# A change to a kernel

A Trainium2 kernel in raw Bass. Each change is traced through the code before it is run; then its result is given, and at the end why.

## The inputs

From the reference program:

~~~python
kernel_name = 'mk_adaln_ffn_d1_seqx_r2_b56b73'
~~~

The reference program's inputs, by name, type and shape:

~~~text
x: float32 [16, 512, 512]
fside_Bx1x1024x16_0: float32 [16, 1, 512, 16]
cond_1024: float32 [16, 512]
L0_cond_W: float32 [512, 512]
L0_cond_fc_bias: float32 [512]
L0_ffn_w_router: float32 [512, 16]
L0_ffn_b_router: float32 [16]
L0_ffn_w1: float32 [2048, 512]
L0_ffn_b1: float32 [2048]
L0_ffn_w2: float32 [512, 2048]
L0_ffn_b2: float32 [512]
~~~

## The kernel

This version passes the check below. Parts that the changes do not touch are left out, as marked.

~~~python
from contextlib import ExitStack
import concourse.bass as bass
from concourse import mybir
P = 128
NB = 16
NTOK = 512
D = 512
NE = 16
KC = D // P
TOPK = 4
ROWS = NB * NTOK
TILE = 512
FULL = (ROWS * TOPK - NE * (TILE - 1) + TILE - 1) // TILE
HALF = TILE // 2
HALVES = (ROWS * TOPK - FULL * TILE + NE * (HALF - 1)) // HALF
NTILE = FULL + (HALVES + 1) // 2
SLOTS = 4 * NB
LAG = 30
RING = 12
LRING = RING * TILE
LREG = LRING + TILE // 2
W = D + 16
RANK = 16
SUM = 256
NSUM = ROWS // SUM
ZP = 6 * RANK
ZB = ZP + 2
WARM = 48
PRE = 46
LATE = 36
MORE = 39, 43, 55
FOUR = 42
EARLY = 12
AHEAD = EARLY + 8
REST = 256
REST_TABLE = 512
PACED = SLOTS + 13
ALU = mybir.AluOpType
ACT = mybir.ActivationFunctionType
AX = mybir.AxisListType
F32 = mybir.dt.float32
F32R = mybir.dt.float32r
BF16 = mybir.dt.bfloat16
I32 = mybir.dt.int32
LOWRANK_SCALE = 1.0 / (512 * 16)
HI, LO = 0, 1
def unlocked_by(j):
    return (j + 19) // 4 - 1 if j < FULL else NB
def chunks(j):
    return 2 if j == NTILE - 1 and HALVES % 2 == 1 else 4
def experts(j):
    return 1 if j < FULL else chunks(j) // 2
def x_buffer(s):
    return s if s < 4 else s % 2
def x_in(s):
    return 16 if s < 4 else 16 * ((s - 4) // 2 + 2)
def row_buffer(b):
    return b % 3 if b < 6 else b % 2
def rows_sent(b):
    return 64 * sum(row_buffer(i) == row_buffer(b) for i in range(b + 1))
def rows_before(b):
    return max((i for i in range(b) if row_buffer(i) == row_buffer(b)), default=None)
def result_buffers():
    used, at = [], {}
# ... lines 65 to 69 left out
RESULT_BUFFER = result_buffers()
def result_buffer(j):
    return RESULT_BUFFER[j]
def results_sent(j):
    return 16 * sum(chunks(i) for i in range(j + 1) if result_buffer(i) == result_buffer(j))
def results_before(j):
    return max((i for i in range(j) if result_buffer(i) == result_buffer(j)), default=None)
def turn_counts():
    batch, tile, n, taken, bank = {}, {}, 0, [], []
# ... lines 79 to 96 left out
    bank = [n % 2 if n < first else (n - first + 2) % 3 if n < 4 * FOUR else n % 4 for n in range(count)]
    return bank, last_users(bank)
TURN_BATCH, TURN_TILE, TAKEN, TURN_BANK, TURN_USER = turn_counts()
RESULT_BANK, RESULT_USER = result_banks()
# ... lines 101 to 104 left out
def adaln_ffn(nc, xT, xrow, fvT, fuT, cond, fc, wT, wrT, br, w1T, b1T, w2T, b2R, outT):
    with ExitStack() as ctx:
        def sb(name, shape, dt):
            return ctx.enter_context(nc.sbuf_tensor(name, shape, dt))
        def sem(name):
            return ctx.enter_context(nc.semaphore(name))
        xg = nc.dram_tensor("xg", (LREG * NE, W), F32, kind="Internal").ap()
        yt = nc.dram_tensor("yt", (ROWS * TOPK, D), F32, kind="Internal").ap()
        table = nc.dram_tensor("table", (P, 8), I32, kind="Internal").ap()
        gbd = nc.dram_tensor("gbd", (NB, D), F32, kind="Internal").ap()
# ... lines 115 to 131 left out
        upper = sb("upper", [P, P], BF16)
        ones = sb("ones", [P, P], BF16)
        base = sb("base", [P, NE], BF16)
# ... lines 135 to 150 left out
        lim = sb("lim", [P, NE], F32)
        ix = sb("ix", [P, 3, 4, TOPK], I32)
        thr = sb("thr", [NE, NE], F32)
        cmp = sb("cmp", [NE, NE], F32)
        small = sb("small", [NE, 12], F32)
        tpair = sb("tpair", [NE, 2], BF16)
        tpos = sb("tpos", [NE, 1], I32)
        tval = sb("tval", [NE, 2, 4], I32)
        hval = sb("hval", [NE, 2, 4], I32)
        thalf = sb("thalf", [NE, 2], I32)
        hoff = sb("hoff", [NE, 2], F32)
        tzero = sb("tzero", [P, 2, 4], I32)
        tabi = sb("tabi", [P, 2, 2, 4], I32)
# ... lines 164 to 171 left out
        lay = [ctx.enter_context(nc.psum_tensor(f"lay{c}", [P, 512], F32)) for c in range(2)]
        trn = [ctx.enter_context(nc.psum_tensor(f"trn{c}", [P, 512], F32)) for c in range(2)]
        hid = ctx.enter_context(nc.psum_tensor("hid", [P, 512], F32))
        rps = ctx.enter_context(nc.psum_tensor("rps", [P, 512], F32))
        yps = [ctx.enter_context(nc.psum_tensor(f"yps{c}", [P, 512], F32)) for c in range(2)]
        turned = [trn[0], trn[1], lay[0]]
        second_out = [yps[0], yps[1], lay[1], rps]
        over, slot, stop8 = lexp, lsub, top
        fcr = ys[0:NE, 0, 0, :]
        gb = ys[0:NE, 0, 1, :]
        wst = gr[:, 0, :, 0:D]
        spare, ebase, cnt, fold, fnew, isnew, tover, tdif, twice, tsec, tnum, tskip = (
            small[:, n:n + 1] for n in range(12))
        lgT = fu[:, :]
        gs = stx[:, 2:4, :].rearrange("p n d -> p (n d)").rearrange("p (k t) -> p k t", k=KC)
        wls = w2l[:, 0:8, :].rearrange("p (k h) d -> p k h d", h=2)
        uw = w2l[0:ZB, 12, :]
        zs = w2l[0:ZB, 13, :]
        vw = w2l[:, 14, 0:KC * 6 * RANK].rearrange("p (k a h r) -> p k a h r", k=KC, a=3, h=2)
        w2h = xs[:, :, :, :, :].rearrange("p n k h t -> p (n k h) t")
# ... lines 192 to 201 left out
               + [grow[:, n, 2 * m:2 * m + 2, 0:D] for n in range(2) for m in range(2)]
               + [gr[:, n, 2 * m:2 * m + 2, 0:D] for n in range(2) for m in range(2)]
               + [w1f[:, 2 * m:2 * m + 2, :] for m in range(8)])
        gri = gr[:, :, :, :].bitcast(I32)
        s_w = [sem(f"s_w_{k}") for k in range(KC)]
        s_x = [sem(f"s_x_{n}") for n in range(4)]
        s_fv, s_fu, s_c, s_br, s_gb, s_ws, s_t0, s_tb, s_pad, s_b2 = (
            sem(n) for n in ("s_fv", "s_fu", "s_c", "s_br", "s_gb", "s_ws", "s_t0", "s_tb", "s_pad", "s_b2"))
        s_sc = [[sem(f"s_sc_{n}_{q}") for q in range(4)] for n in range(3)]
        s_y = [sem(f"s_y_{n}") for n in range(5)]
        s_yin = [sem(f"s_yin_{n}") for n in range(len(yin))]
        s_xr = [sem(f"s_xr_{n}") for n in range(len(xin))]
        s_out = [sem(f"s_out_{n}") for n in range(4)]
        s_last = [sem(f"s_last_{n}") for n in range(2)]
        s_gr = [sem(f"s_gr_{n}") for n in range(2)]
        g_z, g_id, g_up, g_tok, g_k, g_s, g_pace = (
            sem(n) for n in ("g_z", "g_id", "g_up", "g_tok", "g_k", "g_s", "g_pace"))
        p_z, p_w, p_r, p_lt, p_rk, p_cnt, p_pos, p_tn, p_f1, p_y = (
            sem(n) for n in ("p_z", "p_w", "p_r", "p_lt", "p_rk", "p_cnt", "p_pos", "p_tn", "p_f1", "p_y"))
        a_wh, a_xh, a_v, a_u, a_z, a_gel, a_exp, a_tn, a_hv, a_hh, a_w1, a_w2, a_p2, a_one, a_y = (
            sem(n) for n in ("a_wh", "a_xh", "a_v", "a_u", "a_z", "a_gel", "a_exp", "a_tn", "a_hv", "a_hh",
                             "a_w1", "a_w2", "a_p2", "a_one", "a_y"))
        v_c, v_gb, v_wl, v_xl, v_v, v_u, v_z, v_tn, v_id, v_lg, v_k, v_sub, v_keep, v_ms = (
            sem(n) for n in ("v_c", "v_gb", "v_wl", "v_xl", "v_v", "v_u", "v_z", "v_tn", "v_id", "v_lg",
                             "v_k", "v_sub", "v_keep", "v_ms"))
        v_sv, v_macc, v_ix, v_ta, v_tb, v_hl, v_w1, v_w2, v_p2, v_y, v_one, v_cnt, v_sum = (
            sem(n) for n in ("v_sv", "v_macc", "v_ix", "v_ta", "v_tb", "v_hl", "v_w1", "v_w2", "v_p2", "v_y", "v_one", "v_cnt", "v_sum"))
        block = ctx.enter_context(nc.Block())
        @block.sync
        def _(sp):
            def load_x(s):
                if s >= 4:
                    sp.wait_ge(v_xl, s - 3 if s < 6 else s - 1)
                sp.dma_start(stx[:, x_buffer(s), :], xT[s]).then_inc(s_x[x_buffer(s)], 16)
            def load_v(b):
                if b > 0:
                    sp.wait_ge(v_v, b)
                sp.dma_start(fv[:, :, :], fvT[b]).then_inc(s_fv, 16)
            def load_u(b):
                if b > 0:
# ... lines 242 to 249 left out
            for k in range(KC):
                sp.dma_start(wst[:, k, :], wT[k]).then_inc(s_w[k], 16)
            sp.dma_start(fu[0:ZP, :], fuT[0]).then_inc(s_fu, 16)
            load_v(1)
            sp.wait_ge(s_gb, 16)
            sp.dma_start(fu[ZP:ZB, :], gbd[0:1, :].broadcast_to([2, D])).then_inc(s_fu, 16)
            load_x(4)
            load_x(5)
            sp.wait_ge(v_c, 2)
            for dst, src in ((brc[0:NE, :], br), (wrz[:, :, 0:NE], wrT), (b1c[:, :], b1T)):
                sp.dma_start(dst, src).then_inc(s_br, 16)
            sp.wait_ge(g_z, 5)
            sp.dma_start(table, tzero[:, :, :].rearrange("p h f -> p (h f)")).then_inc(s_t0, 16)
            r = [sp.alloc_register(f"r_sp{n}") for n in range(4)]
            def load_tile(j):
                b = unlocked_by(j)
                if j >= FULL:
                    sp.wait_ge(s_tb, 16 * (NB + 2))
                    b = NB - 1
                else:
                    sp.wait_ge(s_tb, 16 * (b + 1))
                n, size = (experts(j), HALF) if j >= FULL else (1, TILE)
                at = []
                for h in range(n):
                    sp.reg_load(r[2 * (j % 2) + h], table[j:j + 1, 4 * h + 1:4 * h + 2])
                    at.append(sp.snap(r[2 * (j % 2) + h], min_val=0, max_val=LREG * NE - size))
                for i in range(b + 1):
                    if i + 3 > b or i == 5:
                        for q in range(4):
                            sp.wait_ge(s_sc[row_buffer(i)][q], rows_sent(i))
                if j >= FULL:
                    sp.wait_ge(s_pad, 16 * NE)
                if j < 2:
                    sp.wait_ge(v_wl, KC)
                else:
                    sp.wait_ge(p_tn, TURN_TILE[j - 2, 3] + 1)
                    sp.wait_ge(v_id, j - 1)
                    sp.wait_ge(v_w1, per_half(j - 2))
                for h in range(n):
                    sp.dma_start(gr[:, j % 2, size // P * h:size // P * (h + 1), :], xg[bass.DynSlice(at[h], size), :].rearrange(
                        "(p c) d -> p c d", p=P)).then_inc(s_gr[j % 2], 16)
                sp.dma_start(tabi[:, j % 2, :, :].rearrange("p h f -> p (h f)"),
                             table[j:j + 1, :].broadcast_to([P, 8])).then_inc(s_gr[j % 2], 16)
# ... lines 293 to 301 left out
            for s in range(LAG + NTILE):
# ... lines 303 to 310 left out
                if 2 <= s < 2 + NE:
                    sp.dma_start(w1f[:, s - 2, :], w1T[s - 2]).then_inc(s_ws, 16)
                    sp.dma_start(w2f[:, s - 2, :], w2T[s - 2]).then_inc(s_ws, 16)
                if LAG <= s < LAG + 3 * NE and (s - LAG) % 3 == 0:
                    e = (s - LAG) // 3
                    sp.dma_start(xg[e * LREG:e * LREG + HALF, :],
                                 xrow.rearrange("r d -> (r d)")[0:HALF * W].rearrange("(r d) -> r d", d=W)
                                 ).then_inc(s_pad, 16)
                if j in (-4, -2):
                    load_tile(j // 2 + 2)
                if 2 <= j + 2 < NTILE:
                    load_tile(j + 2)
                if s == SLOTS + 16:
                    sp.wait_ge(p_tn, TURN_BATCH[SLOTS - 1] + 1)
                    sp.wait_ge(v_ix, NB)
                    sp.wait_ge(v_p2, NE)
                    sp.wait_ge(v_w2, PRE)
                    sp.wait_ge(p_lt, NB)
                    sp.wait_ge(v_u, NB)
                    sp.dma_start(b2f[:, :], b2R).then_inc(s_b2, 16)
                if s == SLOTS + 16 + 8:
                    for n in (3, 4):
# ... lines 333 to 335 left out
            for n, j in enumerate((NTILE - 2, NTILE - 1)):
                sp.wait_ge(p_tn, TURN_TILE[j, chunks(j) - 1] + 1)
                sp.wait_ge(v_id, j + 1)
                for m in range(2):
# ... lines 340 to 373 left out
        def _(pool):
# ... lines 375 to 377 left out
            pool.memset(tzero[:, :, 0:2], 0).then_inc(g_z, 1)
            pool.memset(tzero[:, :, 2:4], HALF).then_inc(g_z, 1)
            pool.wait_ge(g_z, 5)
            pool.affine_select(out=idf[:, :], in_=idf[:, :], compare_op=ALU.not_equal, fill=1.0, base=0,
                               pattern=[[-1, P]], channel_multiplier=1).then_inc(g_id, 1)
            pool.affine_select(out=upper[:, :], in_=upper[:, :], compare_op=ALU.is_ge, fill=1.0, base=0,
                               pattern=[[-1, P]], channel_multiplier=1).then_inc(g_up, 1)
            for p, each, first in ((0, LRING, 0), (32, HALF, HALF), (64, 0, 1)):
                pool.wait_ge(g_up, 1 + p // 32)
                pool.iota(base[p:p + 1, :], [[each, NE]], base=first, channel_multiplier=0,
                          allow_small_or_imprecise_dtypes=True).then_inc(g_up, 1)
            pool.wait_ge(g_up, 4)
            pool.iota(tokid[:, :], [[TOPK * P, SLOTS]], base=0, channel_multiplier=TOPK).then_inc(g_tok, 1)
            pool.iota(thr[:, :], [[TILE, NE]], base=TILE, channel_multiplier=0,
                      allow_small_or_imprecise_dtypes=True).then_inc(g_k, 1)
            pool.iota(spare[:, :], [[0, 1]], base=96, channel_multiplier=1,
                      allow_small_or_imprecise_dtypes=True).then_inc(g_k, 1)
            pool.iota(ebase[:, :], [[0, 1]], base=HALF, channel_multiplier=LREG,
                      allow_small_or_imprecise_dtypes=True).then_inc(g_k, 1)
            for values in (tval, hval):
                pool.iota(values[:, :, 0], [[0, 2]], base=0, channel_multiplier=1).then_inc(g_k, 1)
                pool.memset(values[:, :, 1:4], 0).then_inc(g_k, 1)
            pool.iota(twice[:, :], [[0, 1]], base=2 * 96, channel_multiplier=2,
                      allow_small_or_imprecise_dtypes=True).then_inc(g_k, 1)
            pool.iota(hoff[:, :], [[HALF, 2]], base=0, channel_multiplier=0,
                      allow_small_or_imprecise_dtypes=True).then_inc(g_k, 1)
            pool.iota(lim[:, :], [[LREG, NE]], base=LREG, channel_multiplier=0,
                      allow_small_or_imprecise_dtypes=True).then_inc(g_k, 1)
            pool.iota(order[:, :], [[1, 2]], base=0, channel_multiplier=2).then_inc(g_k, 1)
            pool.memset(sumk[:, :], 0.0).then_inc(g_s, 1)
            for k in range(KC):
# ... lines 409 to 412 left out
            def rest(s, n):
                if paced[0] > 0:
                    pool.wait_ge(g_pace, paced[0])
                idle = w2l[:, NE - 1, 0:n].bitcast(F32) if s < SLOTS + 7 else rep[:, :, :].rearrange("p q e -> p (q e)")
                pool.memset(idle, 0.0).then_inc(g_pace, 1)
                paced[0] += 1
            def stop():
                pool.memset(pace[:, :], 0.0).then_inc(g_pace, 1)
                paced[0] += 1
                pool.wait_ge(g_pace, paced[0])
            def place_rows(b, q):
                pool.wait_ge(v_ix, b + 1)
                j = 4 * (b - RING + 3) - 1
                if j >= 0:
                    pool.wait_ge(s_gr[j % 2], 32 * (j // 2 + 1))
                    pool.wait_ge(s_gr[1 - j % 2], 32 * ((j - 1) // 2 + 1))
                for k in range(TOPK):
                    pool.indirect_dma_start(
                        out=xg, out_offset=bass.IndirectOffsetOnAxis(ap=ix[:, row_buffer(b), q, k:k + 1], axis=0),
                        in_=grows[row_buffer(b)][:, q, :], in_offset=None).then_inc(s_sc[row_buffer(b)][q], 16)
                    rest(4 * b + q + 7, REST)
            def place_tiles(n):
                pool.wait_ge(v_tb, n + 1)
                if n == 0:
                    pool.wait_ge(s_t0, 16)
                else:
                    pool.wait_ge(s_tb, 16 * n)
                if n < NB:
                    pool.indirect_dma_start(out=table, out_offset=bass.IndirectOffsetOnAxis(ap=tpos[:, 0:1], axis=0),
                                            in_=tval[:, :, :].rearrange("e h f -> e (h f)"),
                                            in_offset=None).then_inc(s_tb, 16)
                    rest(4 * n + 8 if n < NB - 1 else SLOTS + 5, REST_TABLE)
                    return
                for h in range(2):
                    pool.indirect_dma_start(out=table.rearrange("r (h f) -> (r h) f", h=2),
                                            out_offset=bass.IndirectOffsetOnAxis(ap=thalf[:, h:h + 1], axis=0),
                                            in_=hval[:, h, :], in_offset=None).then_inc(s_tb, 16)
                    rest(SLOTS + 8, REST)
            def send(j, c):
                if c % 2 == 0:
                    pool.wait_ge(a_y, 2 * j + c // 2 + 1)
                else:
                    pool.wait_ge(v_y, 2 * j + c // 2 + 1)
                pool.indirect_dma_start(
                    out=yt, out_offset=bass.IndirectOffsetOnAxis(ap=ids[:, j % 8, c:c + 1], axis=0),
                    in_=yss[result_buffer(j)][:, c, :], in_offset=None, bounds_check=ROWS * TOPK - 1,
                    oob_is_err=False).then_inc(s_y[result_buffer(j)], 16)
                if j + LAG + 2 < PACED:
                    rest(j + LAG + 2, REST)
                elif c == 1:
                    stop()
            for s in range(LAG + NTILE + 2):
# ... lines 465 to 468 left out
                    place_rows((s - 7) // 4, (s - 7) % 4)
                if 0 <= j < NTILE:
                    for c in range(chunks(j)):
                        send(j, c)
                if 0 <= s - 7 < SLOTS and not first:
                    place_rows((s - 7) // 4, (s - 7) % 4)
                if q == 0 and 2 <= b <= NB:
                    place_tiles(b - 2)
                if s == 4 * (NB + 1) + 1:
                    place_tiles(NB - 1)
                if s == 4 * (NB + 1) + 4:
                    place_tiles(NB)
        @block.scalar
        def _(act):
            r = [act.alloc_register(f"r_act{n}") for n in range(6)]
            def split_w(k):
                act.wait_ge(s_w[k], 16)
                act.activation(wls[:, k, HI, :], wst[:, k, :], ACT.Copy).then_inc(a_wh, 1)
            def split_x(s):
                b, q = divmod(s, 4)
                act.wait_ge(s_x[x_buffer(s)], x_in(s))
                if b >= 2:
                    act.wait_ge(p_w, 4 * (b - 1))
                act.activation(xs[:, b % 2, :, HI, q * P:(q + 1) * P],
                               stx[:, x_buffer(s), :].rearrange("p (k t) -> p k t", k=KC), ACT.Copy).then_inc(a_xh, 1)
            def split_v(b):
                act.wait_ge(s_fv, 16 * (b + 1))
                if b > 0:
                    act.wait_ge(p_z, b)
# ... lines 498 to 504 left out
            def split_z(b):
                act.wait_ge(p_z, b + 1)
                if b > 0:
                    act.wait_ge(p_w, 4 * b)
                act.activation(zs[0:ZP, :], hid[0:ZP, :], ACT.Copy, scale=LOWRANK_SCALE).then_inc(a_z, 1)
# ... lines 510 to 561 left out
            def split_w2(j, e):
                if j > 0:
                    act.wait_ge(p_y, 4 * j)
                act.activation(w2c[:, HI, :], w2f[:, bass.DynSlice(e, 1), :].rearrange("p a d -> p (a d)"),
                               ACT.Copy).then_inc(a_w2, 1)
# ... lines 567 to 647 left out
        def _(dve):
            chain = [0]
            def step(ins):
                chain[0] += 1
                ins.then_inc(v_k, 1)
                dve.wait_ge(v_k, chain[0])
# ... lines 654 to 663 left out
            def split_x(s):
                b, q = divmod(s, 4)
                cols = slice(q * P, (q + 1) * P)
                dve.wait_ge(a_xh, s + 1)
                dve.tensor_tensor(xs[:, b % 2, :, LO, cols], stx[:, x_buffer(s), :].rearrange("p (k t) -> p k t", k=KC),
                                  xs[:, b % 2, :, HI, cols].bitcast(F32), ALU.subtract).then_inc(v_xl, 1)
# ... lines 670 to 677 left out
            def split_z(b):
                dve.wait_ge(a_z, b + 1)
                dve.scalar_tensor_tensor(zs[32:64, :], hid[32:64, :], LOWRANK_SCALE, zs[32:64, :].bitcast(F32),
                                         ALU.mult, ALU.subtract).then_inc(v_z, 1)
# ... lines 682 to 711 left out
            def choose(b):
                lgs = rps[:, 256:256 + 4 * NE].rearrange("p (q e) -> p q e", q=4)
                dve.wait_ge(p_lt, b + 1)
                step(dve.tensor_reduce(lmax[:, :], lgs, AX.X, ALU.max))
                dve.tensor_tensor(lsub[:, :, :], lgs, lmax[:, :].unsqueeze(2).broadcast_to([P, 4, NE]),
                                  ALU.subtract).then_inc(v_sub, 1)
            def choose_rest(b):
                dve.wait_ge(a_exp, b + 1)
                step(dve.tensor_reduce(lsum[:, :], lexp[:, :, :], AX.X, ALU.add))
                step(dve.reciprocal(lrec[:, :], lsum[:, :]))
                step(dve.tensor_tensor(prob[:, :, 0:NE], lexp[:, :, :],
                                       lrec[:, :].unsqueeze(2).broadcast_to([P, 4, NE]), ALU.mult))
                four(lambda q: dve.max(top[:, q, :], prob[:, q, 0:NE]))
                step(dve.memset(top[:, :, TOPK:8], -1.0))
                four(lambda q: dve.match_replace(rep[:, q, :], top[:, q, :], prob[:, q, :], -2.0))
                if b > 0:
                    dve.wait_ge(p_rk, b)
                dve.tensor_scalar(keep[:, :, :], rep[:, :, 0:NE], -1.5, None, ALU.is_lt).then_inc(v_keep, 1)
                dve.wait_ge(v_keep, b + 1)
                dve.tensor_reduce(msum[:, :], keep[:, :, :].rearrange("p q e -> p e q"), AX.X,
                                  ALU.add).then_inc(v_ms, 1)
            def place(b):
                dve.wait_ge(p_rk, b + 1)
                at = rps[:, 384:384 + 4 * NE].rearrange("p (q e) -> p q e", q=4)
                if b == 0:
                    dve.wait_ge(g_k, 11)
                step(dve.tensor_tensor(over[:, :, :], at, lim[:, :].unsqueeze(1).broadcast_to([P, 4, NE]), ALU.is_gt))
                dve.scalar_tensor_tensor(slot[:, :, :], over[:, :, :], -float(LRING), at,
                                         ALU.mult, ALU.add).then_inc(v_sv, 1)
                dve.wait_ge(v_sv, b + 1)
                step(dve.tensor_tensor(slot[:, :, :], slot[:, :, :], keep[:, :, :], ALU.mult))
                dve.wait_ge(v_ms, b + 1)
                dve.tensor_tensor(macc[:, :], macc[:, :], msum[:, :], ALU.add).then_inc(v_macc, 1)
                four(lambda q: dve.max(stop8[:, q, :], slot[:, q, :]))
                if b == 0:
                    dve.wait_ge(g_tok, 1)
                if rows_before(b) is not None:
                    for q in range(4):
                        dve.wait_ge(s_sc[row_buffer(b)][q], rows_sent(rows_before(b)))
                step(dve.tensor_copy(growis[row_buffer(b)][:, :, D], tokid[:, 4 * b:4 * b + 4]))
                step(dve.tensor_scalar(growis[row_buffer(b)][:, :, D + 1:D + 4], stop8[:, :, 0:TOPK - 1], -1.0, None, ALU.add))
                dve.tensor_scalar(ix[:, row_buffer(b), :, :], stop8[:, :, 0:TOPK], -1.0, None, ALU.add).then_inc(v_ix, 1)
            def full_tiles(b):
                dve.wait_ge(p_cnt, b + 1)
                dve.tensor_copy(cnt[:, :], rps[0:NE, 450:451]).then_inc(v_cnt, 1)
                dve.wait_ge(v_cnt, b + 1)
                step(dve.tensor_scalar(cmp[:, :], thr[:, :], cnt[:, 0:1], None, ALU.is_le))
                step(dve.tensor_reduce(fnew[:, :], cmp[:, :], AX.X, ALU.add))
                step(dve.tensor_tensor(isnew[:, :], fnew[:, :], fold[:, :], ALU.subtract))
                step(dve.tensor_copy(tpair[:, 0:1], fold[:, :]))
                dve.tensor_copy(tpair[:, 1:2], isnew[:, :]).then_inc(v_ta, 1)
            def partial_tiles():
                step(dve.scalar_tensor_tensor(cnt[:, :], fold[:, :], -float(TILE), cnt[:, :], ALU.mult, ALU.add))
                step(dve.tensor_scalar(isnew[:, :], cnt[:, :], 0.5, None, ALU.is_gt))
                step(dve.tensor_scalar(tsec[:, :], cnt[:, :], HALF + 0.5, None, ALU.is_gt))
                step(dve.tensor_tensor(tnum[:, :], isnew[:, :], tsec[:, :], ALU.add))
                step(dve.tensor_scalar(tpair[:, 0:1], fold[:, :], 2.0, None, ALU.mult))
                dve.tensor_copy(tpair[:, 1:2], tnum[:, :]).then_inc(v_ta, 1)
            def list_ends(n):
                if n == 0:
                    dve.wait_ge(g_k, 11)
                elif n < NB:
                    dve.wait_ge(s_tb, 16 * n)
                step(dve.tensor_scalar(tover[:, :], fold[:, :], RING - 0.5, -float(LRING), ALU.is_gt, ALU.mult))
                step(dve.scalar_tensor_tensor(tover[:, :], fold[:, :], float(TILE), tover[:, :], ALU.mult, ALU.add))
                step(dve.tensor_tensor(tover[:, :], tover[:, :], ebase[:, :], ALU.add))
            def tile_rows(n):
                dve.wait_ge(p_pos, n + 1)
                list_ends(n)
                step(dve.tensor_tensor(tdif[:, :], rps[0:NE, 452:453], spare[:, :], ALU.subtract))
                step(dve.scalar_tensor_tensor(tpos[:, :], tdif[:, :], isnew[:, 0:1], spare[:, :], ALU.mult, ALU.add))
                step(dve.tensor_tensor(tval[:, :, 1], tover[:, 0:1].broadcast_to([NE, 2]), hoff[:, :], ALU.add))
                step(dve.tensor_scalar(tval[:, :, 3], tover[:, 0:1].broadcast_to([NE, 2]), float(TILE - 1), None, ALU.add))
                dve.tensor_copy(fold[:, :], fnew[:, :]).then_inc(v_tb, 1)
                dve.wait_ge(v_tb, n + 1)
            def half_rows():
                dve.wait_ge(p_pos, NB + 1)
                list_ends(NB)
                step(dve.tensor_tensor(tdif[:, :], rps[0:NE, 452:453], twice[:, :], ALU.subtract))
                step(dve.scalar_tensor_tensor(thalf[:, 0:1], tdif[:, :], isnew[:, 0:1], twice[:, :], ALU.mult, ALU.add))
                step(dve.scalar_tensor_tensor(tdif[:, :], tdif[:, :], tsec[:, 0:1], twice[:, :], ALU.mult, ALU.add))
                step(dve.tensor_scalar(thalf[:, 1:2], tdif[:, :], 1.0, None, ALU.add))
                step(dve.scalar_tensor_tensor(tskip[:, :], tnum[:, :], float(HALF), cnt[:, :], ALU.mult, ALU.subtract))
                step(dve.tensor_copy(hval[:, 0, 2:3], tskip[:, :]))
                step(dve.tensor_tensor(tskip[:, :], tover[:, :], tskip[:, :], ALU.subtract))
                step(dve.tensor_tensor(tover[:, :], tover[:, :], cnt[:, :], ALU.add))
                step(dve.tensor_copy(hval[:, 0, 1:2], tskip[:, :]))
                step(dve.tensor_scalar(hval[:, 0, 3:4], tskip[:, :], float(HALF - 1), None, ALU.add))
                step(dve.tensor_scalar(hval[:, 1, 1:2], tover[:, :], -float(HALF), None, ALU.add))
                dve.tensor_scalar(hval[:, 1, 3:4], tover[:, :], -1.0, None, ALU.add).then_inc(v_tb, 1)
            def split_w1(j, h):
                if j == 0:
                    dve.wait_ge(s_ws, 32 * NE)
                dve.wait_ge(s_gr[j % 2], rows_in(j))
                dve.reg_load(r[2 * (j % 3) + h], tabi[0:1, j % 2, h, 0:1])
                e = dve.snap(r[2 * (j % 3) + h], min_val=0, max_val=NE - 1)
                dve.wait_ge(a_w1, per_half(j - 1) + h + 1)
                dve.tensor_tensor(w1x[h][:, LO, :], w1f[:, bass.DynSlice(e, 1), :].rearrange("p a d -> p (a d)"),
                                  w1x[h][:, HI, :].bitcast(F32), ALU.subtract).then_inc(v_w1, 1)
                return e
            def presplit_w2(e):
                dve.wait_ge(p_w, SLOTS)
                dve.wait_ge(a_p2, e + 1)
                if e == NE - 1:
                    dve.wait_ge(g_pace, 4 * SLOTS + 4 * (SLOTS + 5 - LAG) + NB)
                dve.tensor_tensor(w2l[:, e, :], w2f[:, e, :], w2h[:, e, :].bitcast(F32), ALU.subtract).then_inc(v_p2, 1)
            def split_w2(j, e):
                dve.wait_ge(a_w2, j + 1)
                dve.tensor_tensor(w2c[:, LO, :], w2f[:, bass.DynSlice(e, 1), :].rearrange("p a d -> p (a d)"),
                                  w2c[:, HI, :].bitcast(F32), ALU.subtract).then_inc(v_w2, 1)
            def hidden(j):
                dve.wait_ge(a_hh, j + 1)
                n = chunks(j) * P
                dve.tensor_tensor(hl[:, 0:n], hv[:, 0:n], hh[:, 0:n].bitcast(F32), ALU.subtract).then_inc(v_hl, 1)
            def result(j, c):
                dve.wait_ge(p_y, 4 * j + c + 1)
                if results_before(j) is not None:
                    dve.wait_ge(s_y[result_buffer(j)], results_sent(results_before(j)))
# ... lines 830 to 891 left out
            for s in range(LAG + NTILE + 1):
                b, q = divmod(s, 4)
                j = s - LAG
                if q == 0 and 1 <= b < NB:
                    split_z(b)
                if s == KC + 1 or q == 2 and 2 <= b <= NB:
                    choose(b - 1)
                if s + 4 < SLOTS:
                    split_x(s + 4)
                if q == 1 and b + 1 < NB:
                    split_v(b + 1)
                if s == 1:
                    dve.wait_ge(s_br, 48)
                if 0 <= j - 1 < PRE:
                    split_w2(j - 1, expert[j - 1][0])
                if s == SLOTS + 3:
                    place(NB - 1)
                if 0 <= j + 1 < NTILE and j != 0:
                    take_ids(j + 1)
                if s == KC + 1 or q == 2 and 2 <= b <= NB:
                    choose_rest(b - 1)
                    if s == KC + 1:
                        place(0)
                if q == 3 and 1 <= b < NB:
                    full_tiles(b - 1)
                if q == 0 and 2 <= b <= NB:
                    tile_rows(b - 2)
                if s == 4 * (NB + 1):
                    full_tiles(NB - 1)
                if s == 4 * (NB + 1) + 1:
                    tile_rows(NB - 1)
                if s == 4 * (NB + 1) + 2:
                    partial_tiles()
                if s == 4 * (NB + 1) + 3:
                    half_rows()
                if s == KC or q == 1 and 2 <= b <= NB:
                    logits(b - 1)
                if j == 0:
                    take_ids(j + 1)
# ... lines 931 to 967 left out
        def _(pe):
# ... lines 969 to 1003 left out
            def turn_batch(s):
# ... lines 1005 to 1008 left out
                for k in range(KC):
                    last = pe.transpose(turned[TURN_BANK[n]][:, k * P:(k + 1) * P], grows[row_buffer(b)][:, q, k * P:(k + 1) * P],
                                        idf[:, :])
                last.then_inc(p_tn, 1)
            def router(s):
                b, half = divmod(s // 2, 2)
                pe.wait_ge(a_tn, TURN_BATCH[s] + 1)
                if s == 1:
                    pe.wait_ge(s_br, 48)
                if b > 0:
                    pe.wait_ge(v_sv, b)
                if b > 0 and half == 1:
                    pe.wait_ge(v_tb, b)
                for k in range(KC):
                    last = pe.matmul(rps[2 * NE * k:2 * NE * (k + 1), half * 256:(half + 1) * 256], wrz[:, k, :],
                                     gs[:, k, :], start=True, stop=True)
                last.then_inc(p_r, 1)
            def turn_logits(b):
                pe.wait_ge(v_lg, b + 1)
                pe.wait_ge(g_s, KC + 1)
                for q in range(4):
                    last = pe.matmul(rps[:, 256 + q * NE:256 + (q + 1) * NE], lgT[:, q * P:(q + 1) * P], sumk[:, :],
                                     start=True, stop=True)
                last.then_inc(p_lt, 1)
            def ranks(b):
                pe.wait_ge(v_keep, b + 1)
                pe.wait_ge(g_up, 4)
                if b > 0:
                    pe.wait_ge(v_macc, b)
                o = rps[:, 384:384 + 4 * NE].rearrange("p (q e) -> p q e", q=4)
                pe.matmul(o, upper[:, :], keep[:, :, :], start=True, stop=False)
                for q in range(3):
                    pe.matmul(o[:, q + 1:4, :], ones[:, :], keep[:, q:q + 1, :].broadcast_to([P, 3 - q, NE]),
                              start=False, stop=False)
                pe.matmul(o, ones[:, :], macc[:, :].unsqueeze(1).broadcast_to([P, 4, NE]), start=False, stop=False)
                pe.matmul(o, ones[:, :], base[:, :].unsqueeze(1).broadcast_to([P, 4, NE]),
                          start=False, stop=True).then_inc(p_rk, 1)
            def counts(b):
                pe.wait_ge(v_macc, b + 1)
                pe.matmul(rps[0:NE, 450:451], macc[:, :], ones[:, 0:1], start=True, stop=True).then_inc(p_cnt, 1)
            def positions(n):
                pe.wait_ge(v_ta, n + 1)
                if n > 0:
                    pe.wait_ge(v_tb, n)
                pe.matmul(rps[0:NE, 452:453], ones[0:NE, 0:NE], tpair[:, 0:1], start=True, stop=False)
                pe.matmul(rps[0:NE, 452:453], upper[0:NE, 0:NE], tpair[:, 1:2], start=False,
                          stop=True).then_inc(p_pos, 1)
            r = [pe.alloc_register(f"r_pe{n}") for n in range(6)]
            expert = {}
            def turn_tile(j, c):
                if c == 0:
                    pe.wait_ge(s_gr[j % 2], rows_in(j))
                    if j >= PRE:
                        expert[j] = []
                        for h in range(experts(j)):
                            pe.reg_load(r[2 * (j % 3) + h], tabi[0:1, j % 2, h, 0:1])
                            expert[j].append(pe.snap(r[2 * (j % 3) + h], min_val=0, max_val=NE - 1))
                n = TURN_TILE[j, c]
                if TURN_BANK[n] == 2:
                    pe.wait_ge(a_gel, SLOTS)
                wait_taken(n)
                for k in range(KC):
                    last = pe.transpose(turned[TURN_BANK[n]][:, k * P:(k + 1) * P], gr[:, j % 2, c, k * P:(k + 1) * P],
                                        idf[:, :])
                last.then_inc(p_tn, 1)
# ... lines 1074 to 1121 left out
            for s in range(LAG + NTILE + 1):
# ... lines 1123 to 1155 left out
                    counts(NB - 1)
                if s == 4 * (NB + 1):
                    positions(NB - 1)
                if s == 4 * (NB + 1) + 2:
                    positions(NB)
                if q == 1 and 2 <= b <= NB:
                    turn_logits(b - 1)
                if q == 2 and 2 <= b <= NB:
                    ranks(b - 1)
def kernel(**inputs):
    import numpy as _np
    import concourse.bacc as _bacc
    from concourse import mybir as _mybir
    from concourse.bass_utils import run_bass_kernel_spmd as _run
    a = {k: _np.asarray(v) for k, v in inputs.items()}
    def lay(v):
        return _np.ascontiguousarray(v)
    f = a["fside_Bx1x1024x16_0"][:, 0]
    arrays = {
        "xT": lay(a["x"].reshape(64, 128, 4, 128).transpose(0, 3, 2, 1).reshape(64, 128, 512)),
        "xrow": lay(a["x"].reshape(8192, 512)),
        "fvT": lay(f.reshape(16, 4, 128, 16).transpose(0, 2, 1, 3)),
        "fuT": lay(_np.broadcast_to(f.transpose(0, 2, 1)[:, None], (16, 6, 16, 512)).reshape(16, 96, 512)),
        "cond": lay(a["cond_1024"].reshape(16, 512)),
        "fc": lay(_np.broadcast_to(a["L0_cond_fc_bias"].reshape(1, 512), (16, 512))),
        "wT": lay(a["L0_cond_W"].transpose(1, 0).reshape(4, 128, 512)),
        "wrT": lay(a["L0_ffn_w_router"].reshape(4, 128, 16).transpose(1, 0, 2)),
        "br": lay(a["L0_ffn_b_router"].reshape(16, 1)),
        "w1T": lay(a["L0_ffn_w1"].reshape(16, 128, 4, 128).transpose(0, 3, 2, 1).reshape(16, 128, 512)),
        "b1T": lay(a["L0_ffn_b1"].reshape(16, 128).transpose(1, 0)),
        "w2T": lay(a["L0_ffn_w2"].transpose(1, 0).reshape(16, 128, 512)),
        "b2R": lay(_np.broadcast_to(a["L0_ffn_b2"].reshape(1, 512), (128, 512))),
    }
    nc = _bacc.Bacc("TRN2", target_bir_lowering=False, num_devices=1, dynamic_dma_scratch_size=2048)
    args = [nc.dram_tensor(n, v.shape, _mybir.dt.from_np(v.dtype), kind="ExternalInput").ap()
            for n, v in arrays.items()]
    args.append(nc.dram_tensor("outT", (8192, 512), _mybir.dt.float32, kind="ExternalOutput").ap())
    adaln_ffn(nc, *args)
    r = _run(nc, [arrays], core_ids=[0])
    return _np.ascontiguousarray(r.results[0]["outT"].reshape(16, 512, 512))
~~~

## The check

Each version is built for the chip and then run in the instruction-level simulator with its race detector on. The run must end, and the outputs must be finite and agree with the reference within bounds. A version can fail by a data race, a semaphore race, a deadlock, NaN or inf, wrong values, a read of memory that it has not written, or a refusal by the build. The simulator fills memory that was never written with NaN and refuses most reads of bytes that still belong to an earlier tile. The race detector takes semaphore waits and drains, with what follows from them, as order. Queue order serves between TensorE's matmuls and transposes, except in the row-tile case below; on another engine it does not order a compute instruction's write after an earlier compute instruction's read, whatever the distance. It also counts as data races, when nothing orders them, two engines on one PSUM bank and 32-partition quadrant, reads included; two matmuls from different row tiles of one tiling mode into one bank and quadrant; and two Pool instructions in which different Q7 cores both read or both write the same 16 partitions, the cores being counted from each operand's start partition. A wait on an engine's compute instruction covers its earlier compute instructions. Most reads of SBUF or PSUM bytes last written under another tensor's name are refused, padding included.

## Change 1, to the kernel above

~~~diff
--- before.py
+++ after.py
@@ -33,7 +33,6 @@
 EARLY = 12
 AHEAD = EARLY + 8
 REST = 256
-REST_TABLE = 512
 PACED = SLOTS + 13
 ALU = mybir.AluOpType
 ACT = mybir.ActivationFunctionType
@@ -154,7 +153,7 @@
         cmp = sb("cmp", [NE, NE], F32)
         small = sb("small", [NE, 12], F32)
         tpair = sb("tpair", [NE, 2], BF16)
-        tpos = sb("tpos", [NE, 1], I32)
+        tbase = sb("tbase", [NE, 1], I32)
         tval = sb("tval", [NE, 2, 4], I32)
         hval = sb("hval", [NE, 2, 4], I32)
         thalf = sb("thalf", [NE, 2], I32)
@@ -180,8 +179,9 @@
         fcr = ys[0:NE, 0, 0, :]
         gb = ys[0:NE, 0, 1, :]
         wst = gr[:, 0, :, 0:D]
-        spare, ebase, cnt, fold, fnew, isnew, tover, tdif, twice, tsec, tnum, tskip = (
+        _, ebase, cnt, fold, fnew, isnew, tover, tdif, twice, tsec, tnum, tskip = (
             small[:, n:n + 1] for n in range(12))
+        onehot = cmp[:, 0:NE // 2].bitcast(BF16)
         lgT = fu[:, :]
         gs = stx[:, 2:4, :].rearrange("p n d -> p (n d)").rearrange("p (k t) -> p k t", k=KC)
         wls = w2l[:, 0:8, :].rearrange("p (k h) d -> p k h d", h=2)
@@ -216,16 +216,16 @@
         s_gr = [sem(f"s_gr_{n}") for n in range(2)]
         g_z, g_id, g_up, g_tok, g_k, g_s, g_pace = (
             sem(n) for n in ("g_z", "g_id", "g_up", "g_tok", "g_k", "g_s", "g_pace"))
-        p_z, p_w, p_r, p_lt, p_rk, p_cnt, p_pos, p_tn, p_f1, p_y = (
-            sem(n) for n in ("p_z", "p_w", "p_r", "p_lt", "p_rk", "p_cnt", "p_pos", "p_tn", "p_f1", "p_y"))
+        p_z, p_w, p_r, p_lt, p_rk, p_cnt, p_pos, p_tn, p_f1, p_y, p_tab = (
+            sem(n) for n in ("p_z", "p_w", "p_r", "p_lt", "p_rk", "p_cnt", "p_pos", "p_tn", "p_f1", "p_y", "p_tab"))
         a_wh, a_xh, a_v, a_u, a_z, a_gel, a_exp, a_tn, a_hv, a_hh, a_w1, a_w2, a_p2, a_one, a_y = (
             sem(n) for n in ("a_wh", "a_xh", "a_v", "a_u", "a_z", "a_gel", "a_exp", "a_tn", "a_hv", "a_hh",
                              "a_w1", "a_w2", "a_p2", "a_one", "a_y"))
         v_c, v_gb, v_wl, v_xl, v_v, v_u, v_z, v_tn, v_id, v_lg, v_k, v_sub, v_keep, v_ms = (
             sem(n) for n in ("v_c", "v_gb", "v_wl", "v_xl", "v_v", "v_u", "v_z", "v_tn", "v_id", "v_lg",
                              "v_k", "v_sub", "v_keep", "v_ms"))
-        v_sv, v_macc, v_ix, v_ta, v_tb, v_hl, v_w1, v_w2, v_p2, v_y, v_one, v_cnt, v_sum = (
-            sem(n) for n in ("v_sv", "v_macc", "v_ix", "v_ta", "v_tb", "v_hl", "v_w1", "v_w2", "v_p2", "v_y", "v_one", "v_cnt", "v_sum"))
+        v_sv, v_macc, v_ix, v_ta, v_tb, v_hl, v_w1, v_w2, v_p2, v_y, v_one, v_cnt, v_sum, v_tab = (
+            sem(n) for n in ("v_sv", "v_macc", "v_ix", "v_ta", "v_tb", "v_hl", "v_w1", "v_w2", "v_p2", "v_y", "v_one", "v_cnt", "v_sum", "v_tab"))
         block = ctx.enter_context(nc.Block())
         @block.sync
         def _(sp):
@@ -261,6 +261,16 @@
             sp.wait_ge(g_z, 5)
             sp.dma_start(table, tzero[:, :, :].rearrange("p h f -> p (h f)")).then_inc(s_t0, 16)
             r = [sp.alloc_register(f"r_sp{n}") for n in range(4)]
+            r_tab = sp.alloc_register("r_tab")
+            def store_tiles(n):
+                sp.wait_ge(v_tab, n + 1)
+                if n == 0:
+                    sp.wait_ge(s_t0, 16)
+                else:
+                    sp.wait_ge(s_tb, 16 * n)
+                sp.reg_load(r_tab, tbase[0:1, 0:1])
+                at = sp.snap(r_tab, min_val=0, max_val=P - NE)
+                sp.dma_start(table[bass.DynSlice(at, NE), :], tval[:, :, :].rearrange("e h f -> e (h f)")).then_inc(s_tb, 16)
             def load_tile(j):
                 b = unlocked_by(j)
                 if j >= FULL:
@@ -320,6 +330,8 @@
                     load_tile(j // 2 + 2)
                 if 2 <= j + 2 < NTILE:
                     load_tile(j + 2)
+                if q == 2 and 2 <= b <= NB + 1:
+                    store_tiles(b - 2)
                 if s == SLOTS + 16:
                     sp.wait_ge(p_tn, TURN_BATCH[SLOTS - 1] + 1)
                     sp.wait_ge(v_ix, NB)
@@ -390,8 +402,6 @@
             pool.iota(tokid[:, :], [[TOPK * P, SLOTS]], base=0, channel_multiplier=TOPK).then_inc(g_tok, 1)
             pool.iota(thr[:, :], [[TILE, NE]], base=TILE, channel_multiplier=0,
                       allow_small_or_imprecise_dtypes=True).then_inc(g_k, 1)
-            pool.iota(spare[:, :], [[0, 1]], base=96, channel_multiplier=1,
-                      allow_small_or_imprecise_dtypes=True).then_inc(g_k, 1)
             pool.iota(ebase[:, :], [[0, 1]], base=HALF, channel_multiplier=LREG,
                       allow_small_or_imprecise_dtypes=True).then_inc(g_k, 1)
             for values in (tval, hval):
@@ -431,18 +441,9 @@
                         out=xg, out_offset=bass.IndirectOffsetOnAxis(ap=ix[:, row_buffer(b), q, k:k + 1], axis=0),
                         in_=grows[row_buffer(b)][:, q, :], in_offset=None).then_inc(s_sc[row_buffer(b)][q], 16)
                     rest(4 * b + q + 7, REST)
-            def place_tiles(n):
-                pool.wait_ge(v_tb, n + 1)
-                if n == 0:
-                    pool.wait_ge(s_t0, 16)
-                else:
-                    pool.wait_ge(s_tb, 16 * n)
-                if n < NB:
-                    pool.indirect_dma_start(out=table, out_offset=bass.IndirectOffsetOnAxis(ap=tpos[:, 0:1], axis=0),
-                                            in_=tval[:, :, :].rearrange("e h f -> e (h f)"),
-                                            in_offset=None).then_inc(s_tb, 16)
-                    rest(4 * n + 8 if n < NB - 1 else SLOTS + 5, REST_TABLE)
-                    return
+            def place_halves():
+                pool.wait_ge(v_tb, NB + 1)
+                pool.wait_ge(s_tb, 16 * NB)
                 for h in range(2):
                     pool.indirect_dma_start(out=table.rearrange("r (h f) -> (r h) f", h=2),
                                             out_offset=bass.IndirectOffsetOnAxis(ap=thalf[:, h:h + 1], axis=0),
@@ -472,12 +473,8 @@
                         send(j, c)
                 if 0 <= s - 7 < SLOTS and not first:
                     place_rows((s - 7) // 4, (s - 7) % 4)
-                if q == 0 and 2 <= b <= NB:
-                    place_tiles(b - 2)
-                if s == 4 * (NB + 1) + 1:
-                    place_tiles(NB - 1)
                 if s == 4 * (NB + 1) + 4:
-                    place_tiles(NB)
+                    place_halves()
         @block.scalar
         def _(act):
             r = [act.alloc_register(f"r_act{n}") for n in range(6)]
@@ -734,7 +731,7 @@
                 dve.wait_ge(p_rk, b + 1)
                 at = rps[:, 384:384 + 4 * NE].rearrange("p (q e) -> p q e", q=4)
                 if b == 0:
-                    dve.wait_ge(g_k, 11)
+                    dve.wait_ge(g_k, 10)
                 step(dve.tensor_tensor(over[:, :, :], at, lim[:, :].unsqueeze(1).broadcast_to([P, 4, NE]), ALU.is_gt))
                 dve.scalar_tensor_tensor(slot[:, :, :], over[:, :, :], -float(LRING), at,
                                          ALU.mult, ALU.add).then_inc(v_sv, 1)
@@ -755,38 +752,58 @@
                 dve.wait_ge(p_cnt, b + 1)
                 dve.tensor_copy(cnt[:, :], rps[0:NE, 450:451]).then_inc(v_cnt, 1)
                 dve.wait_ge(v_cnt, b + 1)
+                if b > 0:
+                    dve.wait_ge(p_tab, b)
                 step(dve.tensor_scalar(cmp[:, :], thr[:, :], cnt[:, 0:1], None, ALU.is_le))
                 step(dve.tensor_reduce(fnew[:, :], cmp[:, :], AX.X, ALU.add))
                 step(dve.tensor_tensor(isnew[:, :], fnew[:, :], fold[:, :], ALU.subtract))
                 step(dve.tensor_copy(tpair[:, 0:1], fold[:, :]))
                 dve.tensor_copy(tpair[:, 1:2], isnew[:, :]).then_inc(v_ta, 1)
             def partial_tiles():
+                dve.wait_ge(p_tab, NB)
                 step(dve.scalar_tensor_tensor(cnt[:, :], fold[:, :], -float(TILE), cnt[:, :], ALU.mult, ALU.add))
                 step(dve.tensor_scalar(isnew[:, :], cnt[:, :], 0.5, None, ALU.is_gt))
                 step(dve.tensor_scalar(tsec[:, :], cnt[:, :], HALF + 0.5, None, ALU.is_gt))
                 step(dve.tensor_tensor(tnum[:, :], isnew[:, :], tsec[:, :], ALU.add))
                 step(dve.tensor_scalar(tpair[:, 0:1], fold[:, :], 2.0, None, ALU.mult))
                 dve.tensor_copy(tpair[:, 1:2], tnum[:, :]).then_inc(v_ta, 1)
-            def list_ends(n):
-                if n == 0:
-                    dve.wait_ge(g_k, 11)
-                elif n < NB:
-                    dve.wait_ge(s_tb, 16 * n)
+            def list_ends():
                 step(dve.tensor_scalar(tover[:, :], fold[:, :], RING - 0.5, -float(LRING), ALU.is_gt, ALU.mult))
                 step(dve.scalar_tensor_tensor(tover[:, :], fold[:, :], float(TILE), tover[:, :], ALU.mult, ALU.add))
                 step(dve.tensor_tensor(tover[:, :], tover[:, :], ebase[:, :], ALU.add))
             def tile_rows(n):
                 dve.wait_ge(p_pos, n + 1)
-                list_ends(n)
-                step(dve.tensor_tensor(tdif[:, :], rps[0:NE, 452:453], spare[:, :], ALU.subtract))
-                step(dve.scalar_tensor_tensor(tpos[:, :], tdif[:, :], isnew[:, 0:1], spare[:, :], ALU.mult, ALU.add))
-                step(dve.tensor_tensor(tval[:, :, 1], tover[:, 0:1].broadcast_to([NE, 2]), hoff[:, :], ALU.add))
-                step(dve.tensor_scalar(tval[:, :, 3], tover[:, 0:1].broadcast_to([NE, 2]), float(TILE - 1), None, ALU.add))
+                if n == 0:
+                    dve.wait_ge(g_k, 10)
+                else:
+                    dve.wait_ge(s_tb, 16 * n)
+                chain[0] += 1
+                dve.tensor_copy(tbase[:, :], rps[0:NE, 452:453]).then_inc(v_k, 1)
+                chain[0] += 1
+                dve.tensor_copy(tpair[:, 0:1], hval[:, 0, 0:1]).then_inc(v_k, 1)
+                chain[0] += 1
+                dve.tensor_scalar(tover[:, :], fold[:, :], RING - 0.5, -float(RING), ALU.is_gt, ALU.mult).then_inc(v_k, 1)
+                step(dve.tensor_scalar(tdif[:, :], rps[0:NE, 453:454], float(TILE), float(TILE), ALU.mult, ALU.add))
+                chain[0] += 1
+                dve.scalar_tensor_tensor(onehot, thr[:, :], tdif[:, 0:1], isnew[:, 0:1].broadcast_to([NE, NE]),
+                                         ALU.is_equal, ALU.mult).then_inc(v_k, 1)
+                step(dve.tensor_tensor(tpair[:, 1:2], tover[:, :], fold[:, :], ALU.add))
                 dve.tensor_copy(fold[:, :], fnew[:, :]).then_inc(v_tb, 1)
                 dve.wait_ge(v_tb, n + 1)
+            def tile_values(n):
+                dve.wait_ge(p_tab, n + 1)
+                chain[0] += 1
+                dve.tensor_copy(tval[:, :, 0], rps[0:NE, 454:455].broadcast_to([NE, 2])).then_inc(v_k, 1)
+                step(dve.tensor_scalar(tover[:, :], rps[0:NE, 455:456], float(TILE), float(HALF), ALU.mult, ALU.add))
+                step(dve.scalar_tensor_tensor(tover[:, :], rps[0:NE, 454:455], float(LREG), tover[:, :], ALU.mult, ALU.add))
+                chain[0] += 1
+                dve.tensor_tensor(tval[:, :, 1], tover[:, 0:1].broadcast_to([NE, 2]), hoff[:, :], ALU.add).then_inc(v_k, 1)
+                dve.wait_ge(v_k, chain[0])
+                dve.tensor_scalar(tval[:, :, 3], tover[:, 0:1].broadcast_to([NE, 2]), float(TILE - 1), None,
+                                  ALU.add).then_inc(v_tab, 1)
             def half_rows():
                 dve.wait_ge(p_pos, NB + 1)
-                list_ends(NB)
+                list_ends()
                 step(dve.tensor_tensor(tdif[:, :], rps[0:NE, 452:453], twice[:, :], ALU.subtract))
                 step(dve.scalar_tensor_tensor(thalf[:, 0:1], tdif[:, :], isnew[:, 0:1], twice[:, :], ALU.mult, ALU.add))
                 step(dve.scalar_tensor_tensor(tdif[:, :], tdif[:, :], tsec[:, 0:1], twice[:, :], ALU.mult, ALU.add))
@@ -813,7 +830,7 @@
                 dve.wait_ge(p_w, SLOTS)
                 dve.wait_ge(a_p2, e + 1)
                 if e == NE - 1:
-                    dve.wait_ge(g_pace, 4 * SLOTS + 4 * (SLOTS + 5 - LAG) + NB)
+                    dve.wait_ge(g_pace, 4 * SLOTS + 4 * (SLOTS + 5 - LAG))
                 dve.tensor_tensor(w2l[:, e, :], w2f[:, e, :], w2h[:, e, :].bitcast(F32), ALU.subtract).then_inc(v_p2, 1)
             def split_w2(j, e):
                 dve.wait_ge(a_w2, j + 1)
@@ -912,6 +929,8 @@
                     choose_rest(b - 1)
                     if s == KC + 1:
                         place(0)
+                if q == 2 and 2 <= b <= NB:
+                    tile_values(b - 2)
                 if q == 3 and 1 <= b < NB:
                     full_tiles(b - 1)
                 if q == 0 and 2 <= b <= NB:
@@ -921,6 +940,7 @@
                 if s == 4 * (NB + 1) + 1:
                     tile_rows(NB - 1)
                 if s == 4 * (NB + 1) + 2:
+                    tile_values(NB - 1)
                     partial_tiles()
                 if s == 4 * (NB + 1) + 3:
                     half_rows()
@@ -1019,6 +1039,8 @@
                     pe.wait_ge(v_sv, b)
                 if b > 0 and half == 1:
                     pe.wait_ge(v_tb, b)
+                if b > 1 and half == 1:
+                    pe.wait_ge(v_tab, b - 1)
                 for k in range(KC):
                     last = pe.matmul(rps[2 * NE * k:2 * NE * (k + 1), half * 256:(half + 1) * 256], wrz[:, k, :],
                                      gs[:, k, :], start=True, stop=True)
@@ -1050,9 +1072,16 @@
                 pe.wait_ge(v_ta, n + 1)
                 if n > 0:
                     pe.wait_ge(v_tb, n)
-                pe.matmul(rps[0:NE, 452:453], ones[0:NE, 0:NE], tpair[:, 0:1], start=True, stop=False)
-                pe.matmul(rps[0:NE, 452:453], upper[0:NE, 0:NE], tpair[:, 1:2], start=False,
+                last = n == NB
+                o = 452 if last else 453
+                pe.matmul(rps[0:NE, 452:453], ones[0:NE, 0:NE], tpair[:, 0:1], start=True, stop=not last)
+                pe.matmul(rps[0:NE, o:o + 1], upper[0:NE, 0:NE], tpair[:, 1:2], start=not last,
                           stop=True).then_inc(p_pos, 1)
+            def tile_list(n):
+                pe.wait_ge(v_tb, n + 1)
+                if n > 0:
+                    pe.wait_ge(v_tab, n)
+                pe.matmul(rps[0:NE, 454:456], onehot, tpair[:, :], start=True, stop=True).then_inc(p_tab, 1)
             r = [pe.alloc_register(f"r_pe{n}") for n in range(6)]
             expert = {}
             def turn_tile(j, c):
@@ -1160,6 +1189,8 @@
                     positions(NB)
                 if q == 1 and 2 <= b <= NB:
                     turn_logits(b - 1)
+                if q == 1 and 2 <= b <= NB + 1:
+                    tile_list(b - 2)
                 if q == 2 and 2 <= b <= NB:
                     ranks(b - 1)
 def kernel(**inputs):
~~~

### Trace

1. Hunks in order.
- `REST_TABLE` goes; `tpos` becomes `tbase`; `spare` goes; `onehot` is a bf16 view of `cmp[:, 0:8]`.
- New semaphores `p_tab`, `v_tab`.
- SP: `store_tiles(n)` copies `tval` to 16 rows of `table` at offset `tbase`, counts on `s_tb`, and runs at s = 4(n+2)+2.
- Pool: one `g_k` iota goes; `place_tiles` shrinks to `place_halves`.
- DVE: `g_k` waits 11 to 10; `p_tab` waits in `full_tiles` and `partial_tiles`; `tile_rows` reads `rps` columns 452 and 453, writes `tbase`, `tpair`, `onehot`; new `tile_values` reads columns 454 and 455; the `g_pace` wait loses `NB`.
- PE: `router` waits on `v_tab`; `positions` writes 452 and 453 separately for n < NB; new `tile_list(n)` writes `rps[0:NE, 454:456]` at s = 4(n+2)+1.

2. Constants. FULL = 25103 // 512 = 49, HALVES = 11760 // 256 = 45, NTILE = 72, SLOTS = 64.

3. Does `g_k` reach 10? `thr`, `ebase`, four for `tval` and `hval`, `twice`, `hoff`, `lim`, `order`: 10. The old count with `spare` was 11, matching the old constant.

4. Does the `g_pace` wait still fit? The removed branch held 16 `rest` calls. What remains on `w2l` is 4·64 = 256 from `place_rows` and the sends with j + 32 < 71, 39 tiles × 4 = 156. The sum is 412, and the new wait is 256 + 4·39 = 412. The removed waits on `s_t0` and `s_tb` reappear in `store_tiles`.

5. Can SP block itself on `s_tb`? `store_tiles(n)` stands after `load_tile` in its slot.
- `load_tile(0)` at s = 26 needs b = 3, stored at s = 22.
- `load_tile(1)` at s = 28 needs b = 4, stored at s = 26.
- `load_tile(5)` at s = 33 needs b = 5, stored at s = 30.
- `load_tile(48)` at s = 76 needs b = 15, stored at s = 70.

`place_halves` waits for 256 and adds 32, giving the 16·18 that half tiles await. SP lines 303 to 310, which place the x loads and would define `b` and `q`, are left out.

6. SBUF orders of the new names.
- `onehot` is written in `tile_rows(n)` before `v_tb` reaches n+1, which `tile_list(n)` awaits; the bytes stay under the name `cmp`.
- `full_tiles(b)` rewrites `cmp` and `tpair` after `dve.wait_ge(p_tab, b)`, which covers `tile_list(b-1)`.
- `tile_rows(n)` rewrites `tpair` after `p_pos` ≥ n+1, and `tbase` after `s_tb` ≥ 16n, the DMA that follows SP's `reg_load`. That wait also frees `tval` for `tile_values(n)`.
- The unwaited instructions between `step` calls touch different tensors or columns, and each `step` waits for the whole chain.

These are all ordered. The bf16 outputs land in SBUF, and no new instruction has two PSUM tensor inputs.

7. Values of a filled row. `tbase` is the sum of `fold`, at most 64, inside `max_val` 112. Column 453 is the rank of the expert among new ones; `thr[e, r] = 512(r+1)` equals `tdif` at r = rank. The matmul gives the expert number and `fold` modulo 12, both exact in bf16. `tover` = 512·m + 256 + e·LREG, the old formula. Each of the 452, 453 and 454 writes for n < NB has `start=True`, nothing accumulates on them and none stands between the matmuls of `ranks`, so clearing bits costs nothing.

8. `rps` is `[P, 512]` fp32, one bank. Columns 256–319, 384–447 and 450–455 share it, and partitions 0–15 lie in quadrant 0. The Trainium skill, page "PSUM — Partial Sum Buffer", states that two engines on one bank and quadrant collide even at different addresses, so guards must go by bank and quadrant. Each new access to `rps` is therefore tested against the other engine.

9. Is `tile_list(0)` ordered with `choose(1)`? At s = 9 PE issues `turn_logits(1)`, ending in `then_inc(p_lt, 1)`, then `tile_list(0)`, whose only wait is `pe.wait_ge(v_tb, 1)`, met by `tile_rows(0)` at DVE s = 8. At s = 10 DVE opens with `choose(1)`: `dve.wait_ge(p_lt, 2)`, then reads `rps[:, 256:320]` on all partitions. `p_lt` = 2 covers PE only up to `turn_logits(1)`. The first `p_tab` wait on DVE is in `tile_values(0)`, later in that slot. PE does not wait for `v_sub`. On the printed lines the matmul into columns 454–455 and the `tensor_reduce` are unordered. DVE lines 931 to 967 lie between `logits(1)` and `choose(1)` and are left out, so this pair alone is not certain.

10. Is `tile_values(0)` ordered with `ranks(1)`? On DVE no hidden line lies in this path. At DVE s = 10 `choose_rest(1)` raises `v_keep` to 2, issues the `msum` reduce, and the next call is `tile_values(0)`: `dve.wait_ge(p_tab, 1)`, then `tensor_copy(tval[:, :, 0], rps[0:NE, 454:455]...)` and two more reads of `rps`.
- PE at s = 10 runs `ranks(1)`, with waits `v_keep` ≥ 2, `g_up` ≥ 4, `v_macc` ≥ 1, and writes `rps[:, 384:448]` on all quadrants. All three waits are met by instructions that precede `tile_values(0)`.
- In the other direction, `p_tab` = 1 comes from `tile_list(0)`, issued before `ranks(1)`. The wait in `choose_rest(1)` is `p_rk` ≥ 1, which is `ranks(0)`. No earlier DVE wait can cover `ranks(1)`, since it cannot start before `v_keep` = 2.
- A hidden PE line of s = 10 cannot hold a `v_tab` wait, as every use of that new name is in the diff: `router` waits for `v_tab` ≥ b−1 at `half == 1`. `router` of batch 2, half 1, would wait for 1, but it also waits for `v_sv` ≥ 2, from `place(1)`, which needs `p_rk` ≥ 2. It therefore stands after `ranks(1)` in the queue.

So six matmuls write bank `rps`, quadrant 0, while DVE reads it, with no order either way. One `v_keep` increment releases both.

11. Middle and last trips. At s = 34, `tile_values(6)` waits for `p_tab` ≥ 7 and `ranks(7)` for `v_keep` ≥ 8: the same gap. At s = 66 it is `tile_values(14)` against `ranks(15)`. Only `tile_values(15)` at s = 70 has no `ranks` beside it, and `positions(NB)` follows it through `v_ta` ≥ 17.

12. Does `router` meet `tile_values`? Its half-1 write for batch b waits for `v_tab` ≥ b−1, covering `tile_values(b-2)`. Its place in the PE loop is left out, so the remaining pairs are not traced.

13. Unfilled table rows. `tzero` gave them fields (0, 0, 256, 256). `store_tiles` overwrites 16 rows, and a row with no new expert gets expert 0, offsets 256 and 512, field 2 = 0, field 3 = 767. Halves that `place_halves` does not fill keep these. One of their readers, `take_ids`, is left out; wrong values are possible there, from tile 49 on.

14. Weighing. No count or wait cycle was found that would stop the run before s = 9, and the new operands look legal. The pair in step 9 would be met first and is unordered on the printed lines. The pair in step 10 follows later in DVE's slot, is unordered on every schedule, and depends on no hidden wait. The unfilled rows of step 13 come far later and are only possible. The run should stop with a PSUM bank conflict on `rps`, quadrant 0, between TensorE and VectorE in the second batch.

Verdict before the run: it fails with a data race (chance of passing: 4 in 100).

### Result

The version failed with a data race.

~~~text
PsumBankConflict: PSUM bank conflict (core 0): DVE READ(rps) and the earlier PE WRITE(rps) both use PSUM bank 5, partitions 0-31, and nothing orders them: the earlier instruction is PE instruction #272 and engine DVE is only synchronized with PE instructions through #271.
Prior Instruction I-15607 :  PE Matmult wait:S[v_tb]>=1 out=[dt.float32@rps_set+454:[[512, 16], [1, 2]]] in=[dt.bfloat16@tpair_set:[[2, 16], [1, 2]], dt.bfloat16@cmp_set:[[32, 16], [1, 16]]] start_tensor_calc=True stop_tensor_calc=True tile_size=(32, 32) tile_position=(0, 0)  update:S[p_tab]++1
Current Instruction I-10280 : DVE TensorReduce wait:S[p_lt]>=2 out=[dt.float32@lmax_set:[[4, 128], [1, 4]]] in=[dt.float32@rps_set+256:[[512, 128], [16, 4], [1, 16]]] op=AluOpType.max axis=AxisListType.X  update:S[v_k]++1
~~~

## Trying a fix

Step 9 found it: PE instruction #272 is `tile_list(0)`, whereas `p_lt` ≥ 2 in `choose(1)` covers PE through #271, `turn_logits(1)`. Step 10 names the sister gap. Order `tile_list` between `logits` and `turn_logits`, and `tile_values` before `v_keep`.

~~~diff
--- before.py
+++ after.py
@@ -914,4 +914,6 @@
                 if s == KC + 1 or q == 2 and 2 <= b <= NB:
                     choose(b - 1)
+                if q == 2 and 2 <= b <= NB:
+                    tile_values(b - 2)
                 if s + 4 < SLOTS:
                     split_x(s + 4)
@@ -930,6 +932,4 @@
                     if s == KC + 1:
                         place(0)
-                if q == 2 and 2 <= b <= NB:
-                    tile_values(b - 2)
                 if q == 3 and 1 <= b < NB:
                     full_tiles(b - 1)
@@ -1080,4 +1080,6 @@
             def tile_list(n):
                 pe.wait_ge(v_tb, n + 1)
+                if n < NB - 1:
+                    pe.wait_ge(v_lg, n + 2)
                 if n > 0:
                     pe.wait_ge(v_tab, n)
@@ -1188,8 +1190,8 @@
                 if s == 4 * (NB + 1) + 2:
                     positions(NB)
+                if q == 1 and 2 <= b <= NB + 1:
+                    tile_list(b - 2)
                 if q == 1 and 2 <= b <= NB:
                     turn_logits(b - 1)
-                if q == 1 and 2 <= b <= NB + 1:
-                    tile_list(b - 2)
                 if q == 2 and 2 <= b <= NB:
                     ranks(b - 1)
~~~

`tile_list` now shares the `v_lg` and `p_lt` window of `turn_logits`, and `v_keep` makes `ranks` follow all reads in `tile_values`. The added wait repeats the one that `turn_logits` makes next, so no cycle appears. The last list has no `turn_logits` and is guarded by `v_tb` and `v_ta`. The main risks are a left-out access to `rps` and the unfilled rows of step 13, which likely repeat valid rows of expert 0. A pass is more likely than not. Chance of passing: 75 in 100.

The patched version stopped with an error in the simulator.

~~~text
RuntimeError: Attempt to update semaphore #115 s_tb in software dma but it must start at 0 and instead its value is 256
~~~

### A second try, on top of the first

The run shows the first fault gone: the bank conflict no longer appears, and a fault that it hid shows. The message names `s_tb` with value 256. `store_tiles` runs 16 times on SP, each adding 16, so 16 · 16 = 256; then `place_halves` issues its first Pool DMA with `.then_inc(s_tb, 16)`. Software DMA demands a semaphore that starts at 0. The change's move of the tile stores from Pool to SP mixed both kinds on one count. The halves need a count that only Pool DMAs raise. `s_sc[2][0]` serves: `row_buffer` gives 2 only for batches 2 and 5, so it rests at 128. `place_halves` must wait for that, and `load_tile` for 128 + 32 = 160. No further semaphore is spent.

~~~diff
--- before.py
+++ after.py
@@ -275,5 +275,5 @@
                 b = unlocked_by(j)
                 if j >= FULL:
-                    sp.wait_ge(s_tb, 16 * (NB + 2))
+                    sp.wait_ge(s_sc[2][0], rows_sent(5) + 32)
                     b = NB - 1
                 else:
@@ -445,8 +445,9 @@
                 pool.wait_ge(v_tb, NB + 1)
                 pool.wait_ge(s_tb, 16 * NB)
+                pool.wait_ge(s_sc[2][0], rows_sent(5))
                 for h in range(2):
                     pool.indirect_dma_start(out=table.rearrange("r (h f) -> (r h) f", h=2),
                                             out_offset=bass.IndirectOffsetOnAxis(ap=thalf[:, h:h + 1], axis=0),
-                                            in_=hval[:, h, :], in_offset=None).then_inc(s_tb, 16)
+                                            in_=hval[:, h, :], in_offset=None).then_inc(s_sc[2][0], 16)
                     rest(SLOTS + 8, REST)
             def send(j, c):
~~~

`s_tb` is now raised only by SP and ends at 256, and `s_sc[2][0]` only by Pool, 128 then 160. The two late increments follow those that any wait for 128 counts, so they cannot race with it. Half tiles wait for both halves. Remaining risks are a left-out wait for 288 on `s_tb`, which would deadlock, and the unfilled rows of step 13, whose repeated stores may clash or give wrong values. A pass stays more likely than not. Chance of passing: 74 in 100.

The patched version passed the check.

The pass bears out both patches together; the patched version was not run on a chip. They cure both faults. `turn_logits` now also stands behind `tile_list`, and `ranks` behind the reads of `tile_values`, which gives up that overlap. The added Pool wait for 128 only restates an order that the SP waits for batch 5 and `s_tb` give. No run tested it, or the added `v_lg` wait, alone.

## Why change 1 failed

The rule, from the Trainium skill page "PSUM — Partial Sum Buffer", keeps two engines apart per bank and quadrant, whatever the columns. That page measures such overlap on trn2 as a `PSUM_COLLISION` error with mostly wrong data for colliding reads, so a run on a chip can go wrong whenever the two overlap.

Before the change, `turn_logits` carried the count that `choose` awaited with no `tile_list` behind it, and `tile_rows` took its `rps` reads between `p_pos` and `v_tb`.

The second rule is the simulator's: as the message puts it, a semaphore that a software DMA takes up must start at 0, and here other work had already raised it to 256. Before the change the printed raises of `s_tb` all came from Pool's indirect DMAs, so it began at 0 there. With the full tiles stored from SP, the halves have to count elsewhere, and the readers of the half tiles have to follow that count.

The trace in hindsight. Step 9 decided the first stop, and its doubt about left-out DVE lines is settled: none ordered the pair. The pair of step 10 was not reached before that stop; the first try moved `tile_values` ahead of the `v_keep` increment, which orders it. Step 5 added up `s_tb` to 16·18 but did not ask which kind of DMA raises it, and so missed the second fault. Steps 5, 12 and 13 rested on left-out lines. The patched version leaves `store_tiles` and its rows as they were and passed, so the unfilled rows of step 13 bring no failure on these inputs.

To carry over. When a matmul is added into spare columns of a PSUM bank that another engine reads, check whether it stands before or after the TensorE instruction whose semaphore that reader awaits; a wait covers only what was issued up to the increment. Make the same check for each new read of that bank against the matmuls released just before it. When a DMA moves to another engine, check also which kinds of DMA then raise its semaphore, not only the total.
